# A change to a kernel

A Trainium2 kernel in Tile for eight cores. Each change is traced through the code before it is run; then its result is given, and at the end why.

## The inputs

From the reference program:

~~~python
kernel_name = 'mk_xattn_ffn_d1_seqx_r8_21a750'
~~~

The reference program's inputs, by name, type and shape, before any split over the cores:

~~~text
x: bfloat16 [16, 128, 256]
ctx_2048: bfloat16 [16, 128, 256]
L0_xattn_Wq: bfloat16 [256, 256]
L0_xattn_Wk: bfloat16 [64, 256]
L0_xattn_Wv: bfloat16 [64, 256]
L0_xattn_Wfc: bfloat16 [256, 256]
L0_xattn_bfc: bfloat16 [256]
L0_ffn_w_router: bfloat16 [256, 16]
L0_ffn_we1: bfloat16 [16, 256, 128]
L0_ffn_we3: bfloat16 [16, 256, 128]
L0_ffn_we2: bfloat16 [16, 128, 256]
L0_ffn_ws1: bfloat16 [256, 512]
L0_ffn_ws3: bfloat16 [256, 512]
L0_ffn_ws2: bfloat16 [512, 256]
~~~

## The kernel

This version passes the check below.

~~~python
from concourse import bass, libnrt, mybir
BF = mybir.dt.bfloat16
F32 = mybir.dt.float32
ACT = mybir.ActivationFunctionType
ALU = mybir.AluOpType
AX = mybir.AxisListType
ENG = mybir.EngineType
CORES = ("core_a", "core_b", "hbm")
D = 256
E = 16
def input_shard_spec():
    return {
        "x": (CORES, None, None),
        "ctx_2048": (CORES, None, None),
    }
def kernel(tc, ins, outs):
    nc = tc.nc
    out = outs[0]
    with (
        tc.sbuf_pool(name="const", bufs=1) as cp,
        tc.sbuf_pool(name="work", bufs=2) as wp,
        tc.psum_pool(name="big", bufs=2) as pbig,
        tc.psum_pool(name="sm", bufs=2) as psm,
        tc.psum_pool(name="avp", bufs=1) as pav,
        tc.psum_pool(name="flp", bufs=1) as pfl,
    ):
        def ctile(shape, dt, name):
            return cp.tile(shape, dt, name=name)
        xt = ctile([128, 2, D], BF, "xt")
        ct = ctile([128, 2, D], BF, "ct")
        wq = ctile([128, 2, D], BF, "wq")
        wk = ctile([64, D], BF, "wk")
        wv = ctile([64, D], BF, "wv")
        wfc = ctile([128, 2, D], BF, "wfc")
        bfc = ctile([1, D], BF, "bfc")
        wr = ctile([128, 2, E], BF, "wr")
        we1 = ctile([128, E, 2, 128], BF, "we1")
        we3 = ctile([128, E, 2, 128], BF, "we3")
        we2 = ctile([128, E, D], BF, "we2")
        ws1 = ctile([128, 2, 512], BF, "ws1")
        ws3 = ctile([128, 2, 512], BF, "ws3")
        ws2 = ctile([128, 4, D], BF, "ws2")
        nc.sync.dma_start(out=xt[:, 0], in_=ins["x"][0])
        nc.scalar.dma_start(out=ct[:], in_=ins["ctx_2048"][:].rearrange("b p d -> p b d"))
        nc.sync.dma_start(out=wk[:], in_=ins["L0_xattn_Wk"][:])
        nc.sync.dma_start(out=wq[:], in_=ins["L0_xattn_Wq"][:].rearrange("(t p) d -> p t d", p=128))
        nc.sync.dma_start(out=xt[:, 1], in_=ins["x"][1])
        nc.sync.dma_start(out=wv[:], in_=ins["L0_xattn_Wv"][:])
        ident = ctile([128, 128], BF, "ident")
        mk4 = ctile([128, 4, 4], F32, "mk4")
        mask = ctile([128, 4], F32, "mask")
        nhalf = ctile([128, 1], F32, "nhalf")
        ones = ctile([1, 128], BF, "ones")
        dummy = ctile([1, 1], F32, "dummy")
        vaug = ctile([128, 2, 8, 9], BF, "vaug")
        def dma_weights():
            nc.sync.dma_start(out=wfc[:], in_=ins["L0_xattn_Wfc"][:].rearrange("(t p) d -> p t d", p=128))
            nc.sync.dma_start(out=bfc[:], in_=ins["L0_xattn_bfc"][:].unsqueeze(0))
            nc.sync.dma_start(out=wr[:], in_=ins["L0_ffn_w_router"][:].rearrange("(p t) e -> p t e", t=2))
            nc.sync.dma_start(out=ws1[:], in_=ins["L0_ffn_ws1"][:].rearrange("(p t) h -> p t h", t=2))
            nc.sync.dma_start(out=ws3[:], in_=ins["L0_ffn_ws3"][:].rearrange("(p t) h -> p t h", t=2))
            nc.sync.dma_start(out=ws2[:], in_=ins["L0_ffn_ws2"][:].rearrange("(t p) d -> p t d", p=128))
            for q in range(4):
                es = slice(4 * q, 4 * q + 4)
                nc.sync.dma_start(out=we1[:, es], in_=ins["L0_ffn_we1"][es].rearrange("e (p t) h -> p e t h", t=2))
                nc.sync.dma_start(out=we3[:, es], in_=ins["L0_ffn_we3"][es].rearrange("e (p t) h -> p e t h", t=2))
                nc.sync.dma_start(out=we2[:, es], in_=ins["L0_ffn_we2"][es].rearrange("e p d -> p e d"))
        dma_weights()
        def w(shape, dt, tag, bufs=2):
            return wp.tile(shape, dt, name=tag, tag=tag, bufs=bufs)
        def sm(shape, dt, name):
            return psm.tile(shape, dt, name=name, tag="sm")
        def avt(shape, dt, name):
            return pav.tile(shape, dt, name=name, tag="av")
        zt = ctile([128, 512], BF, "zt")
        scr = []
        def fill(n, cols=128):
            if not scr:
                scr.append(pfl.tile([128, 512], F32, name="fill", tag="fill"))
            for _ in range(n):
                nc.tensor.matmul(scr[0][:, 0:cols], lhsT=zt[:, 0:128], rhs=zt[:, 0:cols], start=True, stop=True)
        def bn(src):
            st = w([128, 6], F32, "st")
            nc.vector.bn_stats(st[:], src)
            return st
        def center(src, st):
            mv = w([128, 2], F32, "mv")
            rs = w([128, 1], F32, "rs")
            nc.vector.bn_aggr(mv[:], st[:])
            nc.vector.tensor_scalar_add(rs[:], mv[:, 1:2], 1e-5)
            nc.gpsimd.tensor_tensor(out=rs[:], in0=rs[:], in1=nhalf[:], op=ALU.pow)
            xc = w([128, D], BF, "xc")
            nc.vector.tensor_scalar(out=xc[:], in0=src, scalar1=mv[:, 0:1], scalar2=None, op0=ALU.subtract)
            return xc, rs
        def diag(rs):
            dg = w([128, 128], BF, "dg")
            nc.vector.tensor_scalar(out=dg[:], in0=ident[:], scalar1=rs[:], scalar2=None, op0=ALU.mult)
            return dg
        def flat(t):
            return t[:].rearrange("p a b -> p (a b)")
        ctT = ctile([128, 2, 2, 128], BF, "ctT")
        wkT = ctile([128, 2, 8, 4, 8], BF, "wkT")
        wvT = ctile([128, 2, 64], BF, "wvT")
        wqT = ctile([128, 2, 2, 128], BF, "wqT")
        wfcT = ctile([128, 2, 2, 128], BF, "wfcT")
        kTm = ctile([128, 2, 2, 4, 128], BF, "kTm")
        qT = ctile([128, 2, 2, 128], BF, "qT")
        mask_b = mask[:].unsqueeze(2).broadcast_to([128, 4, 128])
        def ctx_T(b):
            ps = sm([128, 2, 128], BF, "ctps") if b == 0 else avt([128, 2, 128], BF, "ctps")
            for kt in range(2):
                nc.tensor.transpose(ps[:, kt], ct[:, b, kt * 128:(kt + 1) * 128], ident[:])
            nc.scalar.copy(ctT[:, b], ps[:])
        def wk_T():
            ps = sm([128, 2, 64], BF, "wkps")
            for kt in range(2):
                nc.tensor.transpose(ps[:, kt], wk[:, kt * 128:(kt + 1) * 128], ident[0:64, 0:64])
            for kt in range(2):
                nc.vector.tensor_copy(wkT[:, kt], ps[:, kt].rearrange("p (g d) -> p g d", d=8)
                                      .unsqueeze(2).broadcast_to([128, 8, 4, 8]))
        def wv_T():
            ps = sm([128, 2, 64], BF, "wvps")
            for kt in range(2):
                nc.tensor.transpose(ps[:, kt], wv[:, kt * 128:(kt + 1) * 128], ident[0:64, 0:64])
            nc.vector.tensor_copy(wvT[:], ps[:])
        wqps = {}
        def wq_T(ft):
            ps = pbig.tile([128, 2, 128], BF, name="wqps", tag="big")
            for kt in range(2):
                nc.tensor.transpose(ps[:, kt], wq[:, ft, kt * 128:(kt + 1) * 128], ident[:])
            wqps[ft] = ps
        def wq_copy(ft):
            nc.scalar.copy(wqT[:, ft], wqps[ft][:])
        def wfc_T():
            ps = sm([128, 4, 128], BF, "wfps")
            for i in range(4):
                nc.tensor.transpose(ps[:, i], wfc[:, i % 2, (i // 2) * 128:(i // 2 + 1) * 128], ident[:])
            nc.vector.tensor_copy(wfcT[:].rearrange("p a b c -> p (a b c)"), flat(ps))
        def v_proj(b):
            ps = sm([128, 64], F32, "vps")
            for kt in range(2):
                nc.tensor.matmul(ps[:], lhsT=ctT[:, b, kt], rhs=wvT[:, kt], start=kt == 0, stop=kt == 1)
            nc.vector.tensor_copy(vaug[:, b, :, 0:8], ps[:].rearrange("p (g d) -> p g d", d=8))
        def k_mm(ps, b, gs):
            for kt in range(2):
                nc.tensor.matmul(ps, lhsT=wkT[:, kt, gs * 4:(gs + 1) * 4].rearrange("p g r d -> p (g r d)"),
                                 rhs=ctT[:, b, kt], start=kt == 0, stop=kt == 1)
        kps0 = {}
        def k_proj0(gs):
            kps0[gs] = (avt if gs == 0 else sm)([128, 128], F32, "kps")
            k_mm(kps0[gs][:], 0, gs)
        def k_mask_dve(gs):
            nc.vector.tensor_tensor(out=kTm[:, 0, gs], in0=kps0[gs][:].unsqueeze(1).broadcast_to([128, 4, 128]),
                                    in1=mask_b, op=ALU.mult)
        def k_mask_act(gs, hh):
            nc.scalar.activation(out=kTm[:, 0, gs, hh], in_=kps0[gs][:], func=ACT.Copy, scale=mask[:, hh:hh + 1])
        def k_proj1():
            ps = avt([128, 2, 128], F32, "kps1")
            for gs in range(2):
                k_mm(ps[:, gs], 1, gs)
            kt1 = w([128, 2, 128], BF, "kt1", bufs=1)
            nc.vector.tensor_copy(kt1[:], ps[:])
            for gs in range(2):
                nc.gpsimd.tensor_tensor(out=kTm[:, 1, gs], in0=kt1[:, gs].unsqueeze(1).broadcast_to([128, 4, 128]),
                                        in1=mask_b, op=ALU.mult)
        xnTs = {}
        def xn_T(b, xc, dg):
            ps = sm([128, 2, 128], F32, "xnps")
            for kt in range(2):
                nc.tensor.matmul(ps[:, kt], lhsT=xc[:, kt * 128:(kt + 1) * 128], rhs=dg[:], start=True, stop=True)
            xnT = w([128, 2, 128], BF, "xnT")
            nc.vector.tensor_copy(xnT[:], ps[:])
            xnTs[b] = xnT
        def q_mm(ps, b, gs):
            for kt in range(2):
                nc.tensor.matmul(ps, lhsT=wqT[:, gs, kt], rhs=xnTs[b][:, kt], start=kt == 0, stop=kt == 1)
        def q_proj0(gs):
            ps = sm([128, 128], F32, "qps")
            q_mm(ps[:], 0, gs)
            nc.vector.tensor_copy(qT[:, 0, gs], ps[:])
        def q_proj1():
            ps = sm([128, 2, 128], F32, "qps1")
            for gs in range(2):
                q_mm(ps[:, gs], 1, gs)
            nc.vector.tensor_copy(qT[:, 1], ps[:])
        exs = {}
        avs = {}
        def scores(b, c):
            gs, gp = divmod(c, 2)
            sc = pbig.tile([128, 2, 4, 128], F32, name="sc", tag="big")
            for hh in range(4):
                for j in range(2):
                    r = 32 * (gp * 2 + j)
                    nc.tensor.matmul(sc[:, j, hh], lhsT=kTm[r:r + 32, b, gs, hh], rhs=qT[r:r + 32, b, gs],
                                     start=True, stop=True)
            ex = w([128, 8, 128], BF, "ex", bufs=8)
            nc.scalar.activation(out=flat(ex), in_=sc[:].rearrange("p a b c -> p (a b c)"), func=ACT.Exp,
                                 scale=8 ** -0.5)
            exs[b, c] = ex
        def av(b, c):
            if c == 0:
                avs[b] = pav.tile([128, 32, 9], F32, name="av", tag="av")
            for j in range(2):
                for hh in range(4):
                    nc.tensor.matmul(avs[b][:, c * 8 + j * 4 + hh], lhsT=exs[b, c][:, j * 4 + hh],
                                     rhs=vaug[:, b, c * 2 + j], start=True, stop=True)
        oTs = {}
        def attn_out(b):
            t = avs[b]
            rec = w([128, 32], F32, "rec")
            nc.vector.reciprocal(rec[:], t[:, :, 8])
            o = w([128, 32, 8], BF, "o")
            nc.vector.tensor_tensor(out=o[:], in0=t[:, :, 0:8], in1=rec[:].unsqueeze(2).broadcast_to([128, 32, 8]),
                                    op=ALU.mult)
            os_[b] = o
        os_ = {}
        def attn_T(b):
            o = os_[b]
            ps = sm([128, 2, 128], BF, "ops")
            for gs in range(2):
                nc.tensor.transpose(ps[:, gs], o[:, gs * 16:(gs + 1) * 16].rearrange("p a b -> p (a b)"), ident[:])
            oT = w([128, 2, 128], BF, "oT")
            nc.vector.tensor_copy(oT[:], ps[:])
            oTs[b] = oT
        xs, xTs, cws, fpss = {}, {}, {}, {}
        def fc_pre(b):
            fps = sm([128, D], F32, "fps")
            nc.tensor.matmul(fps[:], lhsT=ident[:], rhs=xt[:, b], start=True, stop=False)
            nc.tensor.matmul(fps[:], lhsT=ones[:], rhs=bfc[:], start=False, stop=False)
            fpss[b] = fps
        def fc(b):
            fps = fpss[b]
            for kt in range(2):
                nc.tensor.matmul(fps[:], lhsT=oTs[b][:, kt], rhs=wfcT[:, kt].rearrange("p a b -> p (a b)"),
                                 start=False, stop=kt == 1)
        def ln2(b, xc, rs):
            dg = diag(rs)
            x1 = w([128, D], F32, "x1")
            (nc.vector.tensor_copy if b == 0 else nc.scalar.copy)(x1[:], fpss[b][:])
            xs[b] = x1
            ps = sm([128, 2, 128], F32, "x2ps")
            for kt in range(2):
                nc.tensor.matmul(ps[:, kt], lhsT=xc[:].rearrange("p (k t) -> p k t", t=2)[:, :, kt], rhs=dg[:],
                                 start=True, stop=True)
            xT = w([128, 2, 128], BF, "xT")
            nc.vector.tensor_copy(xT[:], ps[:])
            xTs[b] = xT
        rt = {}
        lpss = {}
        def router_mm(b):
            lps = pfl.tile([128, E], F32, name="lps", tag="fill")
            for kt in range(2):
                nc.tensor.matmul(lps[:], lhsT=xTs[b][:, kt], rhs=wr[:, kt], start=kt == 0, stop=kt == 1)
            lpss[b] = lps
        def router_a(b):
            lps = lpss[b]
            lg = w([128, E], F32, "lg")
            nc.vector.tensor_copy(lg[:], lps[:])
            m8 = w([128, 8], F32, "m8")
            nc.vector.max(m8[:], lg[:])
            nhm = w([128, 1], F32, "nhm")
            nc.vector.tensor_scalar_mul(nhm[:], m8[:, 0:1], -0.5)
            th = w([128, E], F32, "th")
            nc.scalar.activation(out=th[:], in_=lg[:], func=ACT.Tanh, scale=0.5, bias=nhm[:])
            nc.vector.memset(m8[:, 4:8], 3e38)
            mr = w([128, E], F32, "mr")
            nc.vector.match_replace(mr[:], m8[:], lg[:], -3e38)
            rt[b] = th, mr
        def router_b(b):
            th, mr = rt[b]
            den = w([128, E], F32, "den")
            nc.vector.tensor_scalar(out=den[:], in0=th[:], scalar1=-1.0, scalar2=1.0, op0=ALU.mult, op1=ALU.add)
            nc.vector.reciprocal(den[:], den[:])
            ew = w([128, E], F32, "ew")
            nc.vector.scalar_tensor_tensor(out=ew[:], in0=th[:], scalar=1.0, in1=den[:], op0=ALU.add, op1=ALU.mult)
            es = w([128, E], F32, "es")
            ssum = w([128, 1], F32, "ssum")
            nc.vector.scalar_tensor_tensor(out=es[:], in0=mr[:], scalar=-3e38, in1=ew[:], op0=ALU.is_equal,
                                           op1=ALU.mult, accum_out=ssum[:])
            nc.vector.reciprocal(ssum[:], ssum[:])
            cw = w([128, E], BF, "cw")
            nc.vector.tensor_scalar(out=cw[:], in0=es[:], scalar1=ssum[:], scalar2=0.8, op0=ALU.mult, op1=ALU.mult)
            cws[b] = cw
        def cw_bcast(b):
            ps = pfl.tile([E, 128], BF, name="cwps", tag="fill")
            nc.tensor.transpose(ps[:], cws[b][:], ident[:])
            cwT = w([E, 128], BF, "cwT")
            nc.scalar.copy(cwT[:], ps[:])
            dr = tc.dram_tile([E, 128], BF, name=f"cwd{b}")
            nc.sync.dma_start(out=dr[:], in_=cwT[:])
            cb = w([128, E, 128], BF, "cb")
            nc.sync.dma_start(out=cb[:], in_=dr[:].unsqueeze(0).broadcast_to([128, E, 128]))
            cbs[b] = cb
        gts, yps_, ys, cbs = {}, {}, {}, {}
        order = [(b, q) for b in range(2) for q in range(-1, 4)]
        sls = {}
        hps = {}
        def Hmm(i, v):
            b, q = order[i]
            if v == 0:
                hps[i] = pbig.tile([128, 2, 4, 128], F32, name="hp", tag="big")
            for u in range(4):
                for kt in range(2):
                    lw = (ws1, ws3)[v][:, kt, u * 128:(u + 1) * 128] if q < 0 else (we1, we3)[v][:, 4 * q + u, kt]
                    nc.tensor.matmul(hps[i][:, v, u], lhsT=lw, rhs=xTs[b][:, kt], start=kt == 0, stop=kt == 1)
        def Hact(i):
            b, q = order[i]
            hp = hps[i]
            sl = w([128, 512], BF, "sl", bufs=4)
            nc.scalar.activation(out=sl[:], in_=hp[:, 0].rearrange("p a b -> p (a b)"), func=ACT.Silu)
            h3 = w([128, 512], BF, "h3", bufs=4)
            nc.scalar.activation(out=h3[:], in_=hp[:, 1].rearrange("p a b -> p (a b)"), func=ACT.Copy,
                                 scale=0.2 if q < 0 else 1.0)
            sls[i] = sl, h3
        def H(i):
            Hmm(i, 0)
            Hmm(i, 1)
            Hact(i)
        def G(i):
            sl, h3 = sls[i]
            g1 = w([128, 4, 128], BF, "g1", bufs=10)
            nc.vector.tensor_tensor(out=flat(g1), in0=h3[:], in1=sl[:], op=ALU.mult)
            gts[i] = g1
        def M(i):
            b, q = order[i]
            g = w([128, 4, 128], BF, "g", bufs=8)
            nc.vector.tensor_tensor(out=g[:], in0=gts[i][:], in1=cbs[b][:, 4 * q:4 * q + 4], op=ALU.mult)
            gts[i] = g
        def O(i):
            b, q = order[i]
            first, last = q < 0, q == 3
            if first:
                yps_[b] = (avt, sm)[b]([128, D], F32, "yps")
            for u in range(4):
                rw = ws2[:, u] if q < 0 else we2[:, 4 * q + u]
                nc.tensor.matmul(yps_[b][:], lhsT=gts[i][:, u], rhs=rw, start=first and u == 0,
                                 stop=last and u == 3)
        def Y(b):
            y = w([128, D], BF, "yo")
            nc.vector.tensor_tensor(out=y[:], in0=yps_[b][:], in1=xs[b][:], op=ALU.add)
            ys[b] = y
        with tc.manual_schedule(engines={ENG.PE, ENG.Activation, ENG.DVE, ENG.Pool}):
            nc.gpsimd.memset(ident[:], 0.0)
            nc.gpsimd.affine_select(out=ident[:], in_=ident[:], compare_op=ALU.not_equal, fill=1.0,
                                    base=0, pattern=[[-1, 128]], channel_multiplier=1)
            nc.gpsimd.memset(mk4[:], 1.0)
            nc.gpsimd.affine_select(out=mk4[:], in_=mk4[:], compare_op=ALU.is_ge, fill=0.0,
                                    base=0, pattern=[[-32, 4], [-8, 4]], channel_multiplier=1)
            nc.gpsimd.affine_select(out=mk4[:], in_=mk4[:], compare_op=ALU.is_ge, fill=0.0,
                                    base=7, pattern=[[32, 4], [8, 4]], channel_multiplier=-1)
            nc.vector.memset(dummy[:], 0.0)
            nc.vector.memset(zt[:], 0.0)
            fill(5, 512)
            fill(1)
            nc.scalar.activation(out=dummy[:], in_=dummy[:], func=ACT.Exp)
            nc.vector.memset(nhalf[:], -0.5)
            nc.vector.memset(ones[:], 1.0)
            nc.vector.memset(vaug[:], 1.0)
            nc.vector.tensor_reduce(out=mask[:], in_=mk4[:].rearrange("p g h -> p h g"), axis=AX.X, op=ALU.add)
            xc0, rs0 = center(xt[:, 0], bn(xt[:, 0]))
            ctx_T(0)
            wk_T()
            fill(4)
            dg0 = diag(rs0)
            k_proj0(0)
            fill(1)
            st1 = bn(xt[:, 1])
            xn_T(0, xc0, dg0)
            wq_T(0)
            wq_T(1)
            k_proj0(1)
            fill(2)
            k_mask_act(0, 0)
            k_mask_act(0, 1)
            wq_copy(0)
            k_mask_act(0, 2)
            k_mask_act(0, 3)
            q_proj0(0)
            wq_copy(1)
            k_mask_dve(1)
            fill(2)
            ctx_T(1)
            scores(0, 0)
            q_proj0(1)
            xc1, rs1 = center(xt[:, 1], st1)
            scores(0, 1)
            fill(4)
            wfc_T()
            dg1 = diag(rs1)
            wv_T()
            k_proj1()
            scores(0, 2)
            fill(2)
            xn_T(1, xc1, dg1)
            scores(0, 3)
            v_proj(0)
            fill(4)
            q_proj1()
            av(0, 0)
            av(0, 1)
            av(0, 2)
            fill(2)
            av(0, 3)
            fc_pre(0)
            scores(1, 0)
            attn_out(0)
            v_proj(1)
            scores(1, 1)
            fill(2)
            attn_T(0)
            scores(1, 2)
            fill(6)
            fc(0)
            st = bn(fpss[0][:])
            fill(2)
            xc, rs = center(fpss[0][:], st)
            av(1, 0)
            av(1, 1)
            scores(1, 3)
            fill(10)
            ln2(0, xc, rs)
            fill(2)
            av(1, 2)
            av(1, 3)
            attn_out(1)
            Hmm(0, 0)
            Hmm(0, 1)
            attn_T(1)
            Hact(0)
            router_mm(0)
            fc_pre(1)
            Hmm(1, 0)
            fc(1)
            Hmm(1, 1)
            Hact(1)
            router_a(0)
            st = bn(fpss[1][:])
            xc, rs = center(fpss[1][:], st)
            G(0)
            H(2)
            ln2(1, xc, rs)
            H(3)
            router_mm(1)
            router_b(0)
            G(1)
            router_a(1)
            H(4)
            cw_bcast(0)
            G(2)
            router_b(1)
            O(0)
            H(5)
            cw_bcast(1)
            G(3)
            H(6)
            G(4)
            H(7)
            G(5)
            O(5)
            H(8)
            G(6)
            M(1)
            M(2)
            H(9)
            G(7)
            M(3)
            M(4)
            for i in range(1, 5):
                O(i)
            G(8)
            M(6)
            G(9)
            M(7)
            Y(0)
            O(6)
            O(7)
            M(8)
            O(8)
            M(9)
            O(9)
            Y(1)
        everys = [ctile([128, 8, D], BF, f"every{b}") for b in range(2)]
        ov = out[:].rearrange("(r b) p d -> b p r d", b=2)
        with tc.collective(replica_groups=[list(range(8))], shared_outs=[everys[0][:], everys[1][:]], sems=2) as cc:
            for b in range(2):
                for arm in tc.SwitchCoreId([ENG.Pool, ENG.SP], n=128):
                    me = arm.logical % 8
                    base = arm.logical - me
                    phys = [libnrt.logical_to_physical_core_id(base + r, arm.node_id_4, trn_type="TRN2")
                            for r in range(8)]
                    masks = [libnrt.get_dma_mask_from_physical(p, phys[0]) for p in phys]
                    if me == 0:
                        cc.wait_entry_barrier(synchronizes=[everys[b][:]])
                        cc.wait_inc(cc.sems[b], sum(bin(m).count("1") for m in masks[1:]), acquire=[everys[b][:]])
                        nc.sync.dma_start(out=ov[b][:, 1:8], in_=everys[b][:, 1:8])
                        nc.sync.dma_start(out=ov[b][:, 0], in_=ys[b][:])
                    else:
                        dst = libnrt.PhysicalAddress.from_phys(phys[0], node_id=arm.node_id_4)
                        cc.remote_dma(everys[b][:, me], ys[b][:], remote_sem=cc.sems[b], pid=dst.pnc,
                                      routing_id=dst.rid, dma_engine_mask=masks[me])
~~~

## The check

Each version is built for the chip and then run in the instruction-level simulator with its race detector on. The run must end, and the outputs must be finite and agree with the reference within bounds. A version can fail by a data race, a semaphore race, a deadlock, NaN or inf, wrong values, a read of memory that it has not written, or a refusal by the build. The simulator fills memory that was never written with NaN and refuses most reads of bytes that still belong to an earlier tile. Tile gives a tile its slot at its first write; tiles of one tag take their slots in the order in which the code first writes them, while other ready work may be reordered; a deadlock over slots is found when the kernel is built.

## Change 1, to the kernel above

~~~diff
--- before.py
+++ after.py
@@ -8,6 +8,7 @@
 CORES = ("core_a", "core_b", "hbm")
 D = 256
 E = 16
+SHIFT = 32.0
 def input_shard_spec():
     return {
         "x": (CORES, None, None),
@@ -49,6 +50,7 @@
         ident = ctile([128, 128], BF, "ident")
         mk4 = ctile([128, 4, 4], F32, "mk4")
         mask = ctile([128, 4], F32, "mask")
+        shift = ctile([128, 1], F32, "shift")
         nhalf = ctile([128, 1], F32, "nhalf")
         ones = ctile([1, 128], BF, "ones")
         dummy = ctile([1, 1], F32, "dummy")
@@ -195,7 +197,7 @@
                                      start=True, stop=True)
             ex = w([128, 8, 128], BF, "ex", bufs=8)
             nc.scalar.activation(out=flat(ex), in_=sc[:].rearrange("p a b c -> p (a b c)"), func=ACT.Exp,
-                                 scale=8 ** -0.5)
+                                 scale=8 ** -0.5, bias=shift[:])
             exs[b, c] = ex
         def av(b, c):
             if c == 0:
@@ -207,13 +209,27 @@
         oTs = {}
         def attn_out(b):
             t = avs[b]
-            rec = w([128, 32], F32, "rec")
-            nc.vector.reciprocal(rec[:], t[:, :, 8])
+            rec = recs[:, b]
+            nc.vector.reciprocal(rec, t[:, :, 8])
             o = w([128, 32, 8], BF, "o")
-            nc.vector.tensor_tensor(out=o[:], in0=t[:, :, 0:8], in1=rec[:].unsqueeze(2).broadcast_to([128, 32, 8]),
+            nc.vector.tensor_tensor(out=o[:], in0=t[:, :, 0:8], in1=rec.unsqueeze(2).broadcast_to([128, 32, 8]),
                                     op=ALU.mult)
             os_[b] = o
         os_ = {}
+        recs = ctile([128, 2, 32], F32, "recs")
+        clamped = ctile([128, 2, 32], F32, "clamped")
+        fine = ctile([128, 1], F32, "fine")
+        onec = ctile([128, 1], F32, "onec")
+        flag = ctile([1, 1], mybir.dt.int32, "flag")
+        def guard_a():
+            nc.gpsimd.tensor_scalar(out=clamped[:], in0=recs[:], scalar1=1e-25, scalar2=1e30, op0=ALU.max, op1=ALU.min)
+        def guard_b():
+            nc.vector.scalar_tensor_tensor(out=clamped[:], in0=clamped[:], scalar=1.0, in1=recs[:], op0=ALU.mult,
+                                           op1=ALU.is_equal, accum_out=fine[:])
+        def guard_c():
+            ps = pfl.tile([1, 1], F32, name="flps", tag="fill")
+            nc.tensor.matmul(ps[:], lhsT=fine[:], rhs=onec[:], start=True, stop=True)
+            nc.vector.tensor_scalar(out=flag[:], in0=ps[:], scalar1=8192.0, scalar2=None, op0=ALU.not_equal)
         def attn_T(b):
             o = os_[b]
             ps = sm([128, 2, 128], BF, "ops")
@@ -222,7 +238,8 @@
             oT = w([128, 2, 128], BF, "oT")
             nc.vector.tensor_copy(oT[:], ps[:])
             oTs[b] = oT
-        xs, xTs, cws, fpss = {}, {}, {}, {}
+        xTs, cws, fpss = {}, {}, {}
+        xs = [ctile([128, D], F32, f"x1{b}") for b in range(2)]
         def fc_pre(b):
             fps = sm([128, D], F32, "fps")
             nc.tensor.matmul(fps[:], lhsT=ident[:], rhs=xt[:, b], start=True, stop=False)
@@ -235,9 +252,8 @@
                                  start=False, stop=kt == 1)
         def ln2(b, xc, rs):
             dg = diag(rs)
-            x1 = w([128, D], F32, "x1")
+            x1 = xs[b]
             (nc.vector.tensor_copy if b == 0 else nc.scalar.copy)(x1[:], fpss[b][:])
-            xs[b] = x1
             ps = sm([128, 2, 128], F32, "x2ps")
             for kt in range(2):
                 nc.tensor.matmul(ps[:, kt], lhsT=xc[:].rearrange("p (k t) -> p k t", t=2)[:, :, kt], rhs=dg[:],
@@ -291,7 +307,8 @@
             cb = w([128, E, 128], BF, "cb")
             nc.sync.dma_start(out=cb[:], in_=dr[:].unsqueeze(0).broadcast_to([128, E, 128]))
             cbs[b] = cb
-        gts, yps_, ys, cbs = {}, {}, {}, {}
+        gts, yps_, cbs = {}, {}, {}
+        ys = [ctile([128, D], BF, f"y{b}") for b in range(2)]
         order = [(b, q) for b in range(2) for q in range(-1, 4)]
         sls = {}
         hps = {}
@@ -329,16 +346,69 @@
         def O(i):
             b, q = order[i]
             first, last = q < 0, q == 3
-            if first:
+            if first and b not in yps_:
                 yps_[b] = (avt, sm)[b]([128, D], F32, "yps")
             for u in range(4):
                 rw = ws2[:, u] if q < 0 else we2[:, 4 * q + u]
                 nc.tensor.matmul(yps_[b][:], lhsT=gts[i][:, u], rhs=rw, start=first and u == 0,
                                  stop=last and u == 3)
         def Y(b):
-            y = w([128, D], BF, "yo")
-            nc.vector.tensor_tensor(out=y[:], in0=yps_[b][:], in1=xs[b][:], op=ALU.add)
-            ys[b] = y
+            nc.vector.tensor_tensor(out=ys[b][:], in0=yps_[b][:], in1=xs[b][:], op=ALU.add)
+        def attn_max(b):
+            avs[b] = pfl.tile([128, 32, 9], F32, name="avm", tag="fill")
+            for g in range(8):
+                gs, r = g // 4, 32 * (g % 4)
+                sc = sm([128, 4, 128], F32, "scm")
+                nc.tensor.matmul(flat(sc), lhsT=qT[r:r + 32, b, gs], rhs=kTm[r:r + 32, b, gs].rearrange("p h k -> p (h k)"),
+                                 start=True, stop=True)
+                mx = w([128, 4], F32, "mx")
+                nc.vector.tensor_reduce(out=mx[:], in_=sc[:], axis=AX.X, op=ALU.max)
+                df = w([128, 4, 128], F32, "df")
+                nc.vector.tensor_tensor(out=df[:], in0=sc[:], in1=mx[:].unsqueeze(2).broadcast_to([128, 4, 128]),
+                                        op=ALU.subtract)
+                exm = w([128, 4, 128], BF, "exm")
+                nc.scalar.activation(out=flat(exm), in_=flat(df), func=ACT.Exp, scale=8 ** -0.5)
+                pt = pbig.tile([128, 4, 128], BF, name="pt", tag="big")
+                for hh in range(4):
+                    nc.tensor.transpose(pt[:, hh], exm[:, hh], ident[:])
+                exT = w([128, 4, 128], BF, "exT")
+                nc.vector.tensor_copy(exT[:], pt[:])
+                for hh in range(4):
+                    nc.tensor.matmul(avs[b][:, g * 4 + hh], lhsT=exT[:, hh], rhs=vaug[:, b, g], start=True, stop=True)
+        def redo(b):
+            attn_max(b)
+            attn_out(b)
+            attn_T(b)
+            fc_pre(b)
+            fc(b)
+            mv = w([128, 2], F32, "mv")
+            nc.vector.bn_aggr(mv[:], bn(fpss[b][:])[:])
+            rs = w([128, 1], F32, "rs")
+            nc.vector.tensor_scalar_add(rs[:], mv[:, 1:2], 1e-5)
+            nc.scalar.activation(out=rs[:], in_=rs[:], func=ACT.Sqrt)
+            nc.vector.reciprocal(rs[:], rs[:])
+            xc = w([128, D], BF, "xc")
+            nc.vector.tensor_scalar(out=xc[:], in0=fpss[b][:], scalar1=mv[:, 0:1], scalar2=None, op0=ALU.subtract)
+            ln2(b, xc, rs)
+            router_mm(b)
+            router_a(b)
+            router_b(b)
+            cb = w([128, E, 128], BF, "cb")
+            for j in range(4):
+                ps = sm([128, 4, 128], F32, "cbps")
+                for u in range(4):
+                    e = 4 * j + u
+                    nc.tensor.matmul(ps[:, u], lhsT=cws[b][:, e:e + 1].broadcast_to([128, 128]), rhs=ident[:],
+                                     start=True, stop=True)
+                nc.scalar.copy(cb[:, 4 * j:4 * j + 4], ps[:])
+            cbs[b] = cb
+            for i in range(5 * b, 5 * b + 5):
+                H(i)
+                G(i)
+                if order[i][1] >= 0:
+                    M(i)
+                O(i)
+            Y(b)
         with tc.manual_schedule(engines={ENG.PE, ENG.Activation, ENG.DVE, ENG.Pool}):
             nc.gpsimd.memset(ident[:], 0.0)
             nc.gpsimd.affine_select(out=ident[:], in_=ident[:], compare_op=ALU.not_equal, fill=1.0,
@@ -354,6 +424,8 @@
             fill(1)
             nc.scalar.activation(out=dummy[:], in_=dummy[:], func=ACT.Exp)
             nc.vector.memset(nhalf[:], -0.5)
+            nc.vector.memset(shift[:], -SHIFT)
+            nc.gpsimd.memset(onec[:], 1.0)
             nc.vector.memset(ones[:], 1.0)
             nc.vector.memset(vaug[:], 1.0)
             nc.vector.tensor_reduce(out=mask[:], in_=mk4[:].rearrange("p g h -> p h g"), axis=AX.X, op=ALU.add)
@@ -437,12 +509,14 @@
             st = bn(fpss[1][:])
             xc, rs = center(fpss[1][:], st)
             G(0)
+            guard_a()
             H(2)
             ln2(1, xc, rs)
             H(3)
             router_mm(1)
             router_b(0)
             G(1)
+            guard_b()
             router_a(1)
             H(4)
             cw_bcast(0)
@@ -452,6 +526,7 @@
             H(5)
             cw_bcast(1)
             G(3)
+            guard_c()
             H(6)
             G(4)
             H(7)
@@ -471,14 +546,19 @@
             M(6)
             G(9)
             M(7)
-            Y(0)
             O(6)
             O(7)
             M(8)
             O(8)
             M(9)
             O(9)
-            Y(1)
+            rv = nc.values_load(flag[0:1, 0:1], engines=[ENG.PE, ENG.Activation, ENG.DVE], min_val=0, max_val=1)
+            with tc.If(rv == 2) as cond:
+                Y(0)
+                Y(1)
+            with cond.Else():
+                for b in range(2):
+                    redo(b)
         everys = [ctile([128, 8, D], BF, f"every{b}") for b in range(2)]
         ov = out[:].rearrange("(r b) p d -> b p r d", b=2)
         with tc.collective(replica_groups=[list(range(8))], shared_outs=[everys[0][:], everys[1][:]], sems=2) as cc:
~~~

### Trace

1. The hunks in order.
   - `SHIFT` and a [128,1] F32 `shift` are added.
   - The Exp in `scores` gains `bias=shift[:]`.
   - `attn_out` uses `recs[:, b]`. New constant tiles are `recs`, `clamped`, `fine`, `onec`, `flag`. `guard_a/b/c` run on Pool, DVE, then PE and DVE, with a PSUM tile of tag `fill`.
   - `xs` and `ys` become constant tiles.
   - `O` allocates `yps` only when `b not in yps_`.
   - `attn_max` and `redo` are new, using tags `fill`, `sm`, `big` and new work tags `mx`, `df`, `exm`, `exT`.
   - `shift` and `onec` are set by memsets, and the guards are placed in the schedule.
   - `Y(0)` and `Y(1)` move behind `tc.If(rv == 2)`, whose Else runs `redo(0)` and `redo(1)`.

2. The branch. `flag` is written as `ps not_equal 8192.0`, so it is 0 or 1. `rv == 2` is then never true, and every core takes the Else. The output therefore rests on `redo` alone. The `If` arm also writes both `ys`, so `ys[b]` has a writer on each arm before the collective reads it.

3. The shift. Does the Exp read `shift` before it is set? `nc.vector.memset(shift[:], -SHIFT)` precedes the first `scores`, and Tile tracks that read. Numerator and the ones column `t[:, :, 8]` both scale by e^-32, about 1.3e-14, which bf16 represents. With moderate scores the reciprocal is near 1e12, finite in F32.

4. The guards. `recs` is filled for b=0 and b=1 by `attn_out(0)` and `attn_out(1)`, both before `guard_a`. The Pool operation has SBUF operands only. `guard_b` counts 2*32 = 64 equalities per partition, and its two SBUF inputs both start at partition 0. `guard_c` contracts `fine` [128,1] with `onec` [128,1] to [1,1], giving 128*64 = 8192, exact in F32. `onec` is set by Pool early. All three are tracked tiles.

5. Tag `fill`, one bank. Users run `scr`, lps 0, lps 1, cwps 0, cwps 1, flps. `guard_c` comes after `cw_bcast(1)`, and each earlier tile's last access is coded before the next first write. Then `redo(0)` takes it for `avm`: 32*9*4 = 1152 bytes, one bank. `attn_out(0)` is its last reader, and `router_mm(0)` takes it next. `redo(1)` repeats this. No cycle appears.

6. Tag `sm`, two slots. `yps_[1]` took one at `O(5)` and, since `O` no longer allocates again, holds it until `Y(1)` inside `redo(1)`. Does the single other slot suffice? In `redo(0)` it carries scm eight times, each last read by the `df` subtraction. Then comes `ops`, last read by the oT copy, then `fps`. `fps` is read by bn, by the `xc` subtraction, and last by the x1 copy in `ln2`, which stands before the `x2ps` matmuls. After x2ps come four `cbps`, each read by one scalar copy. One slot is enough throughout, and `redo(1)` has the same sequence.

7. Tag `av`, one slot: `yps_[0]` takes it at `O(0)` after `attn_out(1)`. Nothing else asks for it later, because `avm` sits in `fill`. `redo(0)` restarts it with `start=first and u == 0`. Had `O` allocated anew, the old tile would be a question; the guard `b not in yps_` keeps the same one. Does the main path's sum leak in? The Trainium skill's PSUM page says a first matmul clears the bits over the bank and overwrites, so it does not.

8. Tag `big`: two slots of two banks. `pt` is 4*128*2 = 1024 bytes in one bank. It is read by the exT copy and then free, and `hp` follows with `Hact` as its reader. The PSUM total is 4+2+1+1 = 8 banks, unchanged.

9. `attn_max` indices. For g=0: gs=0, r=0. For g=5: gs=1, r=32. For g=7: gs=1, r=96. In `scores`, c=2 and j=1 give gs=1, r=32, column 2*8+4 = 20 and vaug index 5; here g=5 gives column 20 and vaug index 5. lhsT is [32,128] and rhs [32,512], so the output is query by (head, key), 512 F32, exactly one bank. The maximum is taken over the key axis X, and `mx` broadcasts over it. After the transpose `exT` is key by query, as the lhsT against `vaug` needs. The BF transposes use unit step and even runs, so each element lands at its address.

10. Row tiles. Could two row tiles write one bank at once? Each r writes its own scm tile, and a slot is handed on only after DVE has read the old tile. `avs` matmuls contract all 128 rows. Live tiles do not share a bank. `df` has one PSUM input and one SBUF input, within VectorE's limit.

11. LayerNorm in `redo`. It computes Sqrt of var + 1e-5, then reciprocal, the same quantity as pow -0.5, without Pool. The values are loaded on PE, Activation and DVE, so does any Else line use Pool or a queue? `attn_max`, `attn_out`, `attn_T`, `fc_pre`, `fc`, `ln2`, the router, `H`, `G`, `M`, `O` and `Y` use only those three. `center` and `cw_bcast`, which use Pool and SP, are absent.

12. The new `cb`. With lhsT = `cws[b][:, e:e+1]` broadcast to [128,128] and rhs the identity, out[m,n] = cw[n,e], the same content as the DRAM broadcast. j=0 fills experts 0..3 and j=3 fills 12..15. Four finished groups use disjoint columns of one bank, so clearing the bits loses no partial sum.

13. The FFN. For b=1, i runs 5..9 with q = -1..3. i=5 skips `M` and uses ws2; i=9 ends with stop. `M(6)` reads `cbs[1]` 0..3. `xTs`, `cws`, `cbs` are rebound by `redo` before use. `fc_pre` reads `xt`, `bfc`, `ones`, and `attn_max` reads `qT`, `kTm`, `vaug`. All of these are constant tiles with no later writer.

14. Space. New work tiles are `df` 2*2048, `exm` and `exT` 2*1024 each, plus a few hundred bytes; `xs` and `ys` replace work tiles of the same sizes. The growth is far from the limit.

15. Weighing. No step finds a fault. The riskiest new access is the redo's rewrite of `yps_[1]` while it holds one of two `sm` slots; the `b not in yps_` test and the one-at-a-time use of the other slot close it. The remaining doubt is how the builder takes a comparison with 2 on a value bounded by 1 and a branch inside the manual schedule, which the printed lines do not decide. A pass is forecast.

Verdict before the run: it passes the check (chance of passing: 77 in 100).

### Result

The version passed the check.

## Why change 1 passed

A near version deadlocked:

~~~text
concourse.bass_interp.DeadlockException: Deadlock detected!
Tile av_938 (needed by I-954, InstMatmult from kernel.py::377) is waiting for a slot of tag 'av' (without tag= or offset=, a tile's tag is its name) of pool 'avp' (bufs=1); all of that tag's slots are held by yps_735.
If the tiles on a line above must be live at the same time, raise bufs= for their tag or give some of them another tag.
Core 0, ins I-955, InstMatmult from kernel.py::377 deadlocked waiting for instruction I-954, InstMatmult from kernel.py::377 to start in instruction I-955
[cut]
~~~

From that version to this one:

~~~diff
--- before.py
+++ after.py
@@ -239,5 +239,6 @@
             nc.vector.tensor_copy(oT[:], ps[:])
             oTs[b] = oT
-        xs, xTs, cws, fpss = {}, {}, {}, {}
+        xTs, cws, fpss = {}, {}, {}
+        xs = [ctile([128, D], F32, f"x1{b}") for b in range(2)]
         def fc_pre(b):
             fps = sm([128, D], F32, "fps")
@@ -252,7 +253,6 @@
         def ln2(b, xc, rs):
             dg = diag(rs)
-            x1 = w([128, D], F32, "x1")
+            x1 = xs[b]
             (nc.vector.tensor_copy if b == 0 else nc.scalar.copy)(x1[:], fpss[b][:])
-            xs[b] = x1
             ps = sm([128, 2, 128], F32, "x2ps")
             for kt in range(2):
@@ -347,5 +347,5 @@
             b, q = order[i]
             first, last = q < 0, q == 3
-            if first:
+            if first and b not in yps_:
                 yps_[b] = (avt, sm)[b]([128, D], F32, "yps")
             for u in range(4):
@@ -356,5 +356,5 @@
             nc.vector.tensor_tensor(out=ys[b][:], in0=yps_[b][:], in1=xs[b][:], op=ALU.add)
         def attn_max(b):
-            avs[b] = avt([128, 32, 9], F32, "av")
+            avs[b] = pfl.tile([128, 32, 9], F32, name="avm", tag="fill")
             for g in range(8):
                 gs, r = g // 4, 32 * (g % 4)
~~~

The easiest place to break is a tile filled before the branch and last read inside it. `Y(0)` and `Y(1)` read `yps_[b]` and `xs[b]` only in the arms, so pool slots filled on the main path are still held when `redo` starts.

In the near version `attn_max` asked for `avt([128, 32, 9], F32, "av")`, while `O(0)` had already given the single `av` slot to a `yps`. The message says this: `av_938` waits, and all slots are held by `yps_735`. That the hold comes from `Y(0)` in the `If` arm, by the printed lines the only reader of that tile, is likely, as the message names no reader.

Here `avm` takes tag `fill`, whose earlier users have all had their last access by `guard_c`, and `if first and b not in yps_` makes `redo` restart the same `yps` tile, so `av` is never requested again. `x1` had the same shape: two slots, both held by the main path's tiles, and a third write in `ln2(0, ...)`. The constant `xs` tiles remove that request; whether it would have deadlocked was not run.

The deciding rule, a tile filled before the branch and read in one arm holds its slot in the other arm too, fits the message, which names `yps_735` as the holder. A restart with `start=first and u == 0` overwrites, by the Trainium skill's PSUM page.

On a chip. No chip run of this version is shown, and a pass in the simulator leaves that open.

The trace in hindsight. The forecast was right. Step 7 decided it: nothing asks for `av` after `O(0)`, because `avm` is in `fill` and `O` keeps its tile; step 6 does the same for `sm`. Recounts agree: 128*64 = 8192, 4+2+1+1 = 8 banks, column 2*8+4 = 5*4 = 20, `avm` 1152 bytes. Step 14 treated `xs` only as space and missed that constant tiles also remove a third request on two held `x1` slots. Step 7 did not say that `Y(0)` inside the branch is the likely reason why `yps` stays live. Step 15's doubt, the comparison with 2 and the branch inside the manual schedule, is settled for build and simulator.

To carry over. When the last reader of a pooled tile moves into a conditional arm, list every such tile and check that the other arm asks for no further slot of their tags beyond what is free, whether or not it reads those tiles.
